# A change to a kernel

A Trainium2 kernel in raw Bass. Each change is traced through the code before it is run; then its result is given, and at the end why.

## The inputs

From the reference program:

~~~python
kernel_name = 'mk_metaformer_d1_conv_nchw256_r2_ce81ca'
~~~

The reference program's inputs, by name, type and shape:

~~~text
x: float32 [4, 128, 32, 32]
L0_conv_offset_w: float32 [27, 128, 3, 3]
L0_conv_offset_b: float32 [27]
L0_conv_dcn_w: float32 [128, 128, 3, 3]
L0_ffn_W_gat: float32 [128, 16]
L0_ffn_att_src: float32 [4, 4]
L0_ffn_att_dst: float32 [4, 4]
L0_ffn_b_gat: float32 [16]
L0_ffn_ln_gamma: float32 [16]
L0_ffn_ln_beta: float32 [16]
L0_ffn_W1: float32 [4, 128, 256]
L0_ffn_b1: float32 [4, 256]
L0_ffn_W2: float32 [4, 256, 128]
L0_ffn_b2: float32 [4, 128]
L0_ffn_edge_index: int32 [2, 524288]
~~~

## The kernel

This version passes the check below. Parts that the changes do not touch are left out, as marked.

~~~python
from contextlib import ExitStack
import concourse.bass as bass
from concourse import mybir
P = 128
ALU = mybir.AluOpType
ACT = mybir.ActivationFunctionType
AX = mybir.AxisListType
F32 = mybir.dt.float32
BF16 = mybir.dt.bfloat16
I32 = mybir.dt.int32
RMAX = bass.bass_isa.ReduceOp.max
class Steps:
# ... lines 13 to 19 left out
def metaformer(nc, x, offw, offb, dcnw, wgat, att_s, att_d, b_gat, ln_g, ln_b, w1, b1, w2, b2, edges, out,
               general_always=False):
    B, C, H, W = x.shape
# ... lines 23 to 26 left out
    K = 9
# ... lines 28 to 32 left out
    EC = edges.shape[1] // P
    EPS_C, EPS_T = 1e-6, 1e-5
    SEG = 256
    NSEG = EC // SEG
    CAP = 56
    PCAP = 16
    PICKED = 104
    OWN = 56
    REST = 96
    SUB = 10
    NSUB = NT // 4
    PC = SUB * NSUB
# ... lines 45 to 47 left out
    assert PC == OWN + REST // 4 and EC % SEG == 0 and NSEG * 2 == NT and M == LO * LO and NE == 4
    with ExitStack() as ctx:
# ... lines 50 to 57 left out
        lo_rows = nc.dram_tensor("lo_rows", [PC, P], BF16)
# ... lines 59 to 61 left out
        PH, PW = H + 2, W + 2
# ... lines 63 to 66 left out
        def late(shape):
# ... lines 68 to 71 left out
            assert late_at[0] <= B * PH * PW
# ... lines 73 to 76 left out
        arena = sb("arena", [P, 2 * EC + 2 * K * 4 * C])
        cell = arena[:, 2 * EC:].rearrange("p (u k c f) -> p u k c f", u=2, k=K, c=4)
        YI = TB * NE * C
        CELLS = 2 * EC
        assert CELLS == 2 * YI
        n_flat = n_tok[:, :, :].rearrange("p t c -> p (t c)")
        y_img = [flat.rearrange("p (i e c) -> p i e c", i=TB, e=NE) for flat in
                 (n_flat, arena[:, 0:YI], arena[:, YI:2 * YI], arena[:, CELLS:CELLS + YI])]
# ... lines 85 to 87 left out
        t_norm.append(arena[:, CELLS + YI:CELLS + YI + HW].rearrange("p (i c) -> p i c", i=TB))
        AFTER = CELLS + YI + HW
        NSC, NST = 6912, 2 * K * C
        scratch = sb("scratch", [P, NSC])
        samp = scratch[:, NSC - NST:].rearrange("p (u k c) -> p u k c", u=2, k=K)
        ident = sb("ident", [P, P])
# ... lines 94 to 106 left out
        CODES = PARTS * P
        GROUPS = NT // PARTS
        iota_i = arena[:, CELLS:CELLS + CODES].bitcast(I32)
        att_products = arena[:, CELLS + CODES:CELLS + CODES + HE]
        RING = 4
        edge_ring = scratch[:, 2048:2048 + RING * 2 * SEG].bitcast(I32).rearrange("p (r s e) -> p r s e", r=RING, s=2)
# ... lines 113 to 119 left out
        dve_gate = sb("dve_gate", [P, 64])
# ... lines 121 to 131 left out
        pairs1 = sb("pairs1", [P, NSEG * PCAP])
        pairs2 = sb("pairs2", [P, PICKED + 8])
        lost = sb("lost", [P, 2])
        pk_i = sb("pk_i", [P, 6, PC], I32)
        pk_src = sb("pk_src", [P, PC], I32)
        pk_row = sb("pk_row", [P, PC])
        pk_lo = sb("pk_lo", [P, PC], BF16)
        pk_lo_f = sb("pk_lo_f", [P, OWN])
        lo_digits = sb("lo_digits", [P // 2, P], BF16)
        pk_code = sb("pk_code", [P, PC])
        pk_hi = sb("pk_hi", [P, PC])
        pk_group = sb("pk_group", [P, PC])
        pk_void = sb("pk_void", [P, PC])
        pk_bound = sb("pk_bound", [P, 2, PC])
        pk_out = sb("pk_out", [P, 2, PC])
# ... lines 147 to 169 left out
        val = scratch[:, PAIRS:PAIRS + 2 * SUB * VAL].rearrange("p (u c v) -> p u c v", u=2, v=VAL)
        hi_hot = scratch[:, PAIRS + 2 * SUB * VAL:PAIRS + 2 * SUB * (VAL + NT)].rearrange("p (u c i) -> p u c i", u=2, i=NT)
        assert VAL + NT <= P // 2
        NR = 10
        code_hot = arena[:, AFTER:AFTER + NR * CODES].rearrange("p (r l) -> p r l", r=NR)
        assert SUB % NR == 0
        SPREAD = PAIRS + 2 * SUB * (VAL + NT)
        spread = scratch[:, SPREAD:SPREAD + NR * GROUPS * VAL].rearrange("p (r i v) -> p r i v", r=NR, i=GROUPS)
        GROUP = SPREAD + NR * GROUPS * VAL
        group_hot = scratch[:, GROUP:GROUP + 2 * SUB * GROUPS].rearrange("p (u c i) -> p u c i", u=2, i=GROUPS)
        assert GROUP + 2 * SUB * GROUPS <= 6656
        hid = scratch[:, 0:2048].rearrange("p (f t) -> p f t", f=4)
        wins_flat = scratch[:, PAIRS:PAIRS + NT * NE * NE]
        lost_to = scratch[:, PAIRS + NT * NE * NE:PAIRS + NT * NE * (NE + 2)].rearrange("p (n i e) -> p n i e", n=2, i=NT)
        sums = late([P, NT, VAL])
        dn = late([P, 6, NT, HEADS])
        DGROUPS = [(0, 4), (4, 8), (8, SUB)]
        score = late([P, NT, NE])
        gate = late([P, NT, NE])
        cmp = scratch[:, 6656:6912].rearrange("p (n i) -> p n i", n=8)
        general_i = sb("general_i", [P, 1], I32)
        GC = 8
        g_edge = sb("g_edge", [P, 2, GC], I32)
        g_int = sb("g_int", [P, 2, GC], I32)
        g_lohi = sb("g_lohi", [P, 2, GC])
        beta_mean = sb("beta_mean", [P, NE])
        act_gate = sb("act_gate", [P, 4])
        off_sb = arena[:, 0:NT * NOFF].rearrange("p (t c) -> p t c", c=NOFF)
        TK = NT * K
        OROWS = 8
        NCH = H // OROWS
        col_sums = scratch[:, NSC - 2 * OROWS * W - NOFF:NSC - NOFF].rearrange("p (u f) -> p u f", u=2)
        add_taps = scratch[:, NSC - NOFF:NSC]
        (py, px, cy, cx, hy0, hy1, hx0, hx1, mask) = (
            arena[:, NT * NOFF + n * TK:NT * NOFF + (n + 1) * TK].rearrange("p (t k) -> p t k", k=K) for n in range(9))
        (cy_i, cx_i, by_i, bx_i) = (
            arena[:, NT * NOFF + (9 + n) * TK:NT * NOFF + (10 + n) * TK].bitcast(I32).rearrange("p (t k) -> p t k", k=K)
            for n in range(4))
        at = AFTER + NR * CODES
        bigf = arena[:, at:at + NT * VAL]
        big = bigf[:, :].rearrange("p (i h f) -> p i h f", h=HEADS, f=NE + 1)
        at += NT * VAL
        rest = arena[0:32, at:at + 4 * (PICKED - OWN)]
        at += 4 * (PICKED - OWN)
        rest_top = arena[0:32, at:at + REST + 8]
        at += REST + 8
        dst_part = arena[:, at:at + 4 * NT * HEADS].rearrange("p (c h i) -> p c h i", c=4, i=NT)
# ... lines 217 to 225 stand in the diff
            bounds = []
            for k, z in ((c0 + BLOCK, 4.5), (c0 + 1, -4.5)):
                rank = k * (1.0 - 1.0 / (9.0 * k) + z / (3.0 * k ** 0.5)) ** 3
                bounds.append(min(max(int((1.0 - rank / 64.0) * GROUPS), 0), GROUPS - 1))
            return bounds[0], bounds[1] + 1
        def step_window(s):
            bounds = [window(c) for c in range(s * SUB, (s + 1) * SUB)]
            return min(b[0] for b in bounds), max(b[1] for b in bounds)
        CORNERS = 12
        BY_ACT = 7
        QUARTER = [range(0, 2), range(2, 5), range(5, 7), range(7, SUB)]
        banks = [ctx.enter_context(nc.psum_tensor(f"bank{n}", [P, 512], F32)) for n in range(8)]
        x_in = [sem(f"x_in{b}") for b in range(B)]
        w_in, offw_in = sem("w_in"), sem("offw_in")
        ident_ready, ring_ready, pad_ready, add_ready = (sem(n) for n in ("ident_ready", "ring_ready", "pad_ready",
                                                                          "add_ready"))
        cols_done, cols_copied = sem("cols_done"), sem("cols_copied")
        e_in = [sem(f"e_in{r}") for r in range(RING)]
        pool_step = sem("pool_step")
        x_turned, x_copied = sem("x_turned"), sem("x_copied")
        var_ready, root_done = sem("var_ready"), sem("root_done")
        general_known = sem("general_known")
        g_rows_in = [[sem(f"general_{n}_in{u}") for n in ("src", "dst")] for u in range(2)]
        (g_step, g_free, g_edges_in, g_idx, g_lg, g_ex, g_spread, g_used, g_sums, g_gate) = (
            sem("general_" + n) for n in ("step", "free", "edges_in", "idx", "lg", "ex", "spread", "used", "sums",
                                          "gate"))
        normed, n_turned, n_copied = sem("normed"), sem("n_turned"), sem("n_copied")
        cells_out = [sem(f"cells_out{b}") for b in range(B)]
        off_done, off_read, mask_done = sem("off_done"), sem("off_read"), sem("mask_done")
        dve = sem("dve")
        sampled = sem("sampled")
# ... lines 257 to 266 left out
        picked, rest_in, rest_picked, rest_out = (sem(n) for n in ("picked", "rest_in", "rest_picked", "rest_out"))
        lost_ready, lost_done = sem("lost_ready"), sem("lost_done")
# ... lines 269 to 271 left out
        lo_out, lo_in, lo_ready, dst_done = sem("lo_out"), [sem(f"lo_in{u}") for u in range(2)], sem("lo_ready"), sem("dst_done")
        spread_ready, spread_used = sem("spread_ready"), sem("spread_used")
# ... lines 274 to 284 left out
                  (b2_sb[:, :, :], b2.partition_broadcast(P))]
        PARAMS += [(small[:, n, :], v.partition_broadcast(P)) for n, v in enumerate(
            (att_s.rearrange("h e -> (h e)"), att_d.rearrange("h e -> (h e)"), b_gat, ln_g, ln_b))]
        @block.sync
        def _(sp):
            for b in range(B):
                sp.dma_start(chan[:, b * HW:(b + 1) * HW], x[b].rearrange("c h w -> c (h w)")).then_inc(x_in[b], 16)
            sp.wait_ge(pad_ready, 1)
            sp.dma_start(offw_sb[:, :, 0:NOFF], offw).then_inc(offw_in, 16)
            for dst, src in PARAMS:
                sp.dma_start(dst, src).then_inc(w_in, 16)
            for b in range(B):
                sp.wait_ge(normed, b + 1)
                n = b * TB
                sp.dma_start(cells[b][:, 0:C].rearrange("(i p) c -> p i c", p=P), n_tok[:, n:n + TB, :]).then_inc(cells_out[b], 16)
                sp.dma_start(cells[b][P - W:HW - W, C:2 * C].rearrange("(i p) c -> p i c", p=P), n_tok[:, n + 1:n + TB, :])\
                    .then_inc(cells_out[b], 16)
                sp.dma_start(cells[b][0:P - W, C:2 * C], n_tok[W:P, n, :]).then_inc(cells_out[b], 16)
            def segment(it):
                if it >= RING:
                    sp.wait_ge(hot_ready, it - RING + 1)
                for s in range(2):
                    sp.dma_start(edge_ring[:, it % RING, s, :],
                                 edges[s].rearrange("(p e) -> p e", p=P)[:, it * SEG:(it + 1) * SEG]).then_inc(e_in[it % RING], 16)
            def rows(b):
                sp.wait_ge(rows_ready, b + 1)
                i = slice(b * TB, (b + 1) * TB)
                r = slice(b * HW, (b + 1) * HW)
                sp.dma_start(src_rows[r, :].rearrange("(i p) c -> p i c", p=P), trow[:, i, :]).then_inc(rows_out, 16)
                sp.dma_start(dst_rows[r, :].rearrange("(i p) c -> p i c", p=P), a_dst[:, i, :]).then_inc(rows_out, 16)
            for it in range(NSEG):
# ... lines 316 to 323 stand in the diff
                    .then_inc(lo_in[p % 2], 16)
            early = OWN // SUB
            sp.wait_ge(digits_copied, 1)
# ... lines 327 to 349 stand in the diff
                digits_in(p)
            sp.wait_ge(general_known, 1)
            general = sp.value_load(general_i[0:1, 0:1], min_val=0, max_val=1)
            with sp.If(general == 1):
                with sp.Fori(0, EC // GC) as it:
                    sp.wait_ge(g_free, it + 1)
                    for s in range(2):
                        sp.dma_start(g_edge[:, s, :], edges[s].rearrange("(p e) -> p e", p=P)[:, bass.ds(it * GC, GC)])\
                            .then_inc(g_edges_in, 16)
            for g in range(NT // 4):
                sp.wait_ge(res_copied, g + 1)
                b, h = divmod(g, TB // 4)
                sp.dma_start(out[b].rearrange("c h w -> c (h w)")[:, h * 512:(h + 1) * 512],
                             chan[:, g * 512:(g + 1) * 512]).then_inc(res_out, 16)
            sp.wait_ge(res_out, 16 * (NT // 4))
        @block.gpsimd
        def _(pool):
            st = Steps(pool_step)
            st.add(nc.gpsimd.memset(ident[:, :], 0.0))
            pool.wait_ge(pool_step, st.now())
            nc.gpsimd.affine_select(out=ident[:, :], in_=ident[:, :], compare_op=ALU.not_equal, fill=1.0,
                                    base=0, pattern=[[-1, P]], channel_multiplier=1).then_inc(ident_ready, 1)
            nc.gpsimd.memset(ringed[:, :, ::PH - 1, :], 0.0)
            nc.gpsimd.memset(ringed[:, :, 1:PH - 1, ::PW - 1], 0.0).then_inc(ring_ready, 1)
            st.add(nc.gpsimd.memset(last_row[:, :], 1.0))
            pool.wait_ge(pool_step, st.now())
            st.add(nc.gpsimd.affine_select(out=last_row[:, :], in_=last_row[:, :], compare_op=ALU.is_ge, fill=0.0,
                                           base=-(P - 1), pattern=[[0, P]], channel_multiplier=1))
            st.add(nc.gpsimd.iota(iota_i[:, :], [[1, CODES]], base=0, channel_multiplier=0))
            st.add(nc.gpsimd.iota(part_i[:, 0:1], [[0, 1]], base=0, channel_multiplier=1))
            st.add(nc.gpsimd.iota(by_i, [[0, B], [P // W, TB], [1, 3], [0, 3]], base=-1, channel_multiplier=0))
            st.add(nc.gpsimd.iota(bx_i, [[0, NT], [0, 3], [1, 3]], base=-1, channel_multiplier=0))
            st.add(nc.gpsimd.iota(lanes[:, :, :], [[4, LO // 4], [1, 4]], base=0, channel_multiplier=0,
                                  allow_small_or_imprecise_dtypes=True))
            assert st.n == POOL_CONST, st.n
            for c in range(0, PC, BLOCK):
                lo, hi = window(c)
                nc.gpsimd.memset(pk_bound[:, 0, c:c + BLOCK], float(lo))
                ins = nc.gpsimd.memset(pk_bound[:, 1, c:c + BLOCK], float(hi - 1))
            ins.then_inc(bounds_ready, 1)
            for t in range(NT):
                u = t % 2
                if t % TB == 0:
                    pool.wait_ge(cells_out[t // TB], 48)
                    pool.wait_ge(sampled, t // TB + 1)
                for g in range(3):
                    if t >= 2:
                        pool.wait_ge(turned, 3 * (t - 2) + g + 1)
                    for k in range(3 * g, 3 * g + 3):
                        nc.gpsimd.indirect_dma_start(
                            cell[:, u, k, :, :].rearrange("p c f -> p (c f)"), None, squares[t // TB],
                            bass.IndirectOffsetOnAxis(ap=idx_i[:, t, k:k + 1], axis=0))\
                            .then_inc(cells_in[3 * u + g], 16)
            pool.wait_ge(amax_ready, 1)
            nc.gpsimd.partition_all_reduce(amax[:, :], amax_p[:, :], P, RMAX).then_inc(amax_done, 1)
            pool.wait_ge(rows_out, 32 * B)
            for p in range(NSUB):
                u = p % GOT
                if p == 0:
                    pool.wait_ge(pair_idx_ready, 1)
                if p * SUB < OWN <= (p + 1) * SUB - 1:
                    pool.wait_ge(pair_idx_ready, 2)
                if p >= GOT:
# ... lines 413 to 418 stand in the diff
            pool.wait_ge(lost_ready, 1)
            nc.gpsimd.partition_all_reduce(lost_all[:, :], lost[:, 0:1], P, RMAX).then_inc(lost_done, 1)
            pool.wait_ge(general_known, 1)
            general = pool.value_load(general_i[0:1, 0:1], min_val=0, max_val=1)
            with pool.If(general == 1):
                nc.gpsimd.memset(pool_gate[:, 0:2], 0.0).then_inc(g_gate, 1)
                with pool.Fori(0, EC // GC // 2) as it:
                    for u in range(2):
                        pool.wait_ge(g_idx, 2 * it + u + 1)
                        pool.wait_ge(g_gate, 2 * it + u + 1)
                        nc.gpsimd.tensor_tensor(pool_gate[:, 0:1], ident[:, 0:1], ident[:, 1:2], ALU.add).then_inc(g_gate, 1)
                        for c in range(GC):
                            nc.gpsimd.indirect_dma_start(
                                src_got[:, 0, c, :], None, src_rows[:, :],
                                bass.IndirectOffsetOnAxis(ap=src_idx[:, 0, c:c + 1], axis=0)).then_inc(g_rows_in[u][0], 16)
                            nc.gpsimd.indirect_dma_start(
                                dst_got[:, 0, c, :], None, dst_rows[:, :],
                                bass.IndirectOffsetOnAxis(ap=dst_idx[:, 0, c:c + 1], axis=0)).then_inc(g_rows_in[u][1], 16)
            pool.wait_ge(gates_ready, 1)
            for g in range(NT // 4):
                for t in range(4 * g, 4 * g + 2):
                    ins = nc.gpsimd.tensor_scalar(y_of(t)[:, 1, :], y_of(t)[:, 1, :], gate[:, t, 1:2], None, ALU.mult)
                ins.then_inc(second_weighed, 1)
        @block.tensor
        def _(pe):
            pe.wait_ge(ident_ready, 1)
            for b in range(B):
                pe.wait_ge(x_in[b], 16)
                for h in range(2):
                    g = 2 * b + h
                    if g >= 2:
                        pe.wait_ge(x_copied, g - 1)
                    for q in range(4):
                        t = 4 * g + q
                        mm = nc.tensor.transpose(banks[6 + g % 2][:, q * P:(q + 1) * P], chan[:, t * P:(t + 1) * P], ident[:, :])
# ... lines 454 to 465 left out
            for b in range(B):
                pe.wait_ge(normed, b + 1)
                for h in range(2):
# ... lines 469 to 471 left out
                    for q in range(4):
                        mm = nc.tensor.transpose(banks[2 + g % 2][:, q * P:(q + 1) * P], n_tok[:, 4 * g + q, :], ident[:, :])
                    mm.then_inc(n_turned, 1)
                pe.wait_ge(n_copied, 2 * b + 2)
                for j in range(NCH):
# ... lines 477 to 479 left out
                    for ki in range(3):
                        at = (b * PH + j * OROWS + ki) * PW
                        mm = nc.tensor.matmul(banks[m % 2][0:96, 0:OROWS * PW],
                                              offw_sb[:, 3 * ki:3 * ki + 3, :].rearrange("p k c -> p (k c)"),
                                              padded[:, at:at + OROWS * PW], start=(ki == 0), stop=(ki == 2))
# ... lines 485 to 490 left out
            def turn(m):
# ... lines 492 to 494 left out
                for j in range(3):
                    for c in range(4):
                        mm = nc.tensor.matmul(banks[m % 2][:, j * P:(j + 1) * P], cell[:, t % 2, 3 * g + j, c, :], ident[:, :],
# ... lines 498 to 526 left out
            def turn_tokens(b, h, bank):
                for q in range(4):
                    mm = nc.tensor.transpose(banks[bank][:, q * P:(q + 1) * P], t_norm[b][:, 4 * h + q, :], ident[:, :])
# ... lines 530 to 537 left out
            def up(n, f):
                s, e = divmod(n, NE)
                pe.wait_ge(t_copied, s + 1)
                if n >= 1:
                    pe.wait_ge(hid_ready, NF * (n - 1) + f + 1)
                nc.tensor.matmul(banks[4 + f][:, :], w1_sb[:, e, f * P:(f + 1) * P], chan[:, s * 512:(s + 1) * 512],
                                 start=True, stop=True).then_inc(up_done, 1)
            def down(n):
                e = n % NE
                pe.wait_ge(hid_ready, NF * n + NF)
                if n >= 1:
                    pe.wait_ge(y_ready, n)
                for q in range(4):
                    for f in range(NF):
                        mm = nc.tensor.matmul(banks[6][:, q * C:(q + 1) * C],
                                              hid[:, (n % 2) * NF + f, q * P:(q + 1) * P], w2_sb[:, e, f, :],
                                              start=(f == 0), stop=(f == NF - 1))
                mm.then_inc(down_done, 1)
            pe.wait_ge(w_att_ready, 1)
            for m in range(3 * NT):
# ... lines 558 to 563 left out
                if n >= 0 and f < NF:
                    up(n, f)
                if n >= 1 and f == NF:
                    down(n - 1)
# ... lines 568 to 579 left out
            n0 = (3 * NT - FIRST_UP) // 3 - 1
            assert (3 * NT - FIRST_UP) % 3 == 0 and n0 == 20
            down(n0)
            pe.wait_ge(pair_idx_ready, 1)
            pe.wait_ge(conv_read, NT - 1)
            early = OWN // SUB * SUB
            nc.tensor.transpose(banks[2][0:early, 0:P], pk_lo_f[:, 0:early], ident[:, :]).then_inc(digits_turned, 1)
            up(n0 + 1, 0)
            up(n0 + 1, 1)
# ... lines 589 to 598 left out
            mm.then_inc(spread_used, NR)
            down(n0 + 1)
            up(n0 + 2, 0)
            up(n0 + 2, 1)
            pe.wait_ge(hist_copied, 1)
            hv = hist_sb[:, :].rearrange("l (i h) -> l h i", h=2)
            for h in range(2):
                nc.tensor.matmul(banks[7][:, ROW:ROW + NT], fold[:, h, :], hv[:, h, :], start=(h == 0), stop=(h == 1))
            pe.wait_ge(rows_ready, B)
            nc.tensor.matmul(banks[7][:, 0:ROW], last_row[:, :], trow[:, NT - 1, :], start=True, stop=True)\
                .then_inc(last_done, 1)
            def dst_logits(p):
                pe.wait_ge(lo_ready, p + 1)
                if p == 0:
                    pe.wait_ge(last_read, 1)
                else:
                    pe.wait_ge(pair_lg, p)
                lo, hi = step_window(p)
                i0, n = NT // GROUPS * lo, NT // GROUPS * (hi - lo) * HEADS
                for g, (c0, c1) in enumerate(DGROUPS):
                    for c in range(c0, c1):
                        at = (c - c0) * P
                        mm = nc.tensor.matmul(banks[(2, 3, 7)[g]][:, at:at + n], lo_turned[:, p % 2, c, :],
                                              a_dst_heads[:, :, i0:i0 + n // HEADS], start=True, stop=True)
                    mm.then_inc(dst_done, 1)
            def add_pairs(s, u, e, last=False):
                for col in QUARTER[e]:
                    pe.wait_ge(spread_ready, SUB * s + col + 1)
                    r = (s * SUB + col) % NR
                    lo, hi = window(s * SUB + col)
                    for q in range(PARTS):
                        mm = nc.tensor.matmul(sum_part[q][:, lo * VAL:hi * VAL], code_hot[:, r, q * P:(q + 1) * P],
                                              spread[:, r, 0:hi - lo, :], start=False, stop=(last and col == SUB - 1))
                    mm.then_inc(sums_done if last and col == SUB - 1 else spread_used, 1)
            down(n0 + 2)
            up(n0 + 3, 0)
# ... lines 635 to 644 stand in the diff
                    dst_logits(p + 1)
                if n < UNITS:
                    up(n, 0)
                    up(n, 1)
                for e in range(NE):
                    if e == 3 and n < UNITS:
                        down(n)
                    add_pairs(p, p % 2, e, last=(p == NSUB - 1))
            pe.wait_ge(general_known, 1)
            general = pe.value_load(general_i[0:1, 0:1], min_val=0, max_val=1)
            with pe.If(general == 1):
                for h in range(2):
                    mm = nc.tensor.matmul(sum_part[h], zero_f[:, 0:P], zero_f[:, 0:half], start=True, stop=False)
                mm.then_inc(g_used, NR)
                with pe.Fori(0, EC // GC) as it:
                    for col in range(GC):
                        pe.wait_ge(g_spread, GC * it + col + 1)
                        for q in range(PARTS):
                            mm = nc.tensor.matmul(sum_part[q], code_hot[:, col % NR, q * P:(q + 1) * P],
                                                  spread[:, col % NR, :, :], start=False, stop=False)
                        mm.then_inc(g_used, 1)
                for h in range(2):
                    mm = nc.tensor.matmul(sum_part[h], zero_f[:, 0:P], zero_f[:, 0:half], start=False, stop=True)
                mm.then_inc(g_sums, 1)
            for g in range(NT // 4):
                pe.wait_ge(res_ready, g + 1)
                if g >= 2:
                    pe.wait_ge(res_copied, g - 1)
                pe.wait_ge(outputs_weighed, g + 1)
                pe.wait_ge(second_weighed, g + 1)
                for q in range(4):
                    t = 4 * g + q
                    parts = [x_tok[:, t, :], y_of(t)[:, 0, :], y_of(t)[:, 1, :]]
                    for n, part in enumerate(parts):
                        mm = nc.tensor.matmul(banks[4 + g % 2][:, q * P:(q + 1) * P], part, ident[:, :],
# ... lines 680 to 682 left out
        def _(ac):
# ... lines 684 to 698 left out
            def columns(b, chunks):
                for j in chunks:
# ... lines 701 to 704 left out
                    for kj in range(3):
                        rows = slice(32 * kj, 32 * kj + 32)
                        ins = nc.scalar.copy(col_sums[rows, m % 2, :].rearrange("p (y x) -> p y x", x=W),
                                             banks[m % 2][rows, 0:OROWS * PW].rearrange("p (y x) -> p y x", x=PW)
# ... lines 709 to 771 left out
            n0 = 20
            hidden(n0, 1)
            ac.wait_ge(digits_turned, 1)
            early = OWN // SUB * SUB
# ... lines 776 to 787 left out
            for n in range(n0 + 1, PAIR_UNIT):
# ... lines 789 to 791 left out
            for p in range(NSUB):
                if PAIR_UNIT + p < UNITS:
                    hidden(PAIR_UNIT + p, 0)
                    hidden(PAIR_UNIT + p, 1)
                if p < NSUB - 1:
# ... lines 797 to 806 left out
            nc.scalar.sqrt(warm[:, 0:1], ident[:, 0:1])
            root(cmp[:, 1, :], 2 * B + 1)
            nc.scalar.activation(warm[:, 1:2], ident[:, 0:1], ACT.Exp)
# ... lines 810 to 826 left out
        def _(ve):
            st = Steps(dve)
            V = nc.vector
            def done(ins):
                st.add(ins)
                ve.wait_ge(dve, st.now())
# ... lines 833 to 850 left out
            V.memset(lost[:, :], 0.0)
            V.memset(fold[:, :, :], 0.0)
            done(V.memset(dve_gate[:, :], 0.0))
            ve.wait_ge(ident_ready, 1)
            for h in range(2):
                V.tensor_tensor(fold[:, h, h * LO:(h + 1) * LO], ident[:, 0:LO], ident[:, LO:P], ALU.add)
            done(V.tensor_tensor(add_taps, ident[:, 0:NOFF], ident[:, 32:32 + NOFF], ALU.add))
            V.tensor_tensor(add_taps, add_taps, ident[:, 64:64 + NOFF], ALU.add).then_inc(add_ready, 1)
# ... lines 859 to 877 left out
            def sampling(b):
# ... lines 879 to 919 left out
                V.tensor_copy(act_gate[:, 2:3], ident[:, 0:1]).then_inc(sampled, 1)
# ... lines 921 to 927 left out
            V.tensor_copy(act_gate[:, 3:4], ident[:, 0:1]).then_inc(w_att_ready, 1)
# ... lines 929 to 962 left out
            def outputs(n):
                s, e = divmod(n, NE)
                ve.wait_ge(down_done, n + 1)
                V.tensor_tensor(y_img[s // 2][:, (s % 2) * 4:(s % 2) * 4 + 4, e, :],
                                banks[6][:, :].rearrange("p (q c) -> p q c", q=4),
                                b2_sb[:, e, :].unsqueeze(1).to_broadcast([P, 4, C]), ALU.add).then_inc(y_ready, 1)
# ... lines 969 to 975 left out
            def token_rows(b, bank):
# ... lines 977 to 984 left out
                V.tensor_copy(act_gate[:, 1:2], ident[:, 0:1]).then_inc(rows_ready, 1)
                V.tensor_copy(act_gate[:, 3:4], ident[:, 0:1]).then_inc(proj_read, 1)
# ... lines 987 to 1000 left out
            def unpack_kept(it):
# ... lines 1002 to 1004 left out
                V.tensor_tensor(lost[:, 0:1], lost[:, 0:1], kept[:, CAP:CAP + 1], ALU.max)
                V.scalar_tensor_tensor(out=lost[:, 1:2], in0=kept[:, PCAP:PCAP + 1], scalar=float(M) + 0.5,
                                       in1=lost[:, 1:2], op0=ALU.is_gt, op1=ALU.max)
                V.tensor_copy(pairs1[:, it * PCAP:(it + 1) * PCAP], kept[:, 0:PCAP])
# ... lines 1009 to 1015 left out
            def pick_pairs(tops, left, r0, n, last):
                for r in range(r0 // 8, (r0 + n) // 8):
                    top = tops[:, 8 * r:8 * r + 8]
                    done(V.max(top, left))
                    done(V.match_replace(left, top, left, 0.0))
                if last:
                    done(V.max(tops[:, r0 + n:r0 + n + 8], left))
            def turn_keys():
                key, row = turned_keys
                done(V.tensor_scalar(key, pairs1[:, :], -1.0, None, ALU.add))
                V.tensor_scalar(row, key, 12, None, ALU.arith_shift_right)
                done(V.tensor_scalar(key, key, M - 1, None, ALU.bitwise_and))
                done(V.scalar_tensor_tensor(out=pairs1[:, :], in0=key, scalar=float(M), in1=row, op0=ALU.mult, op1=ALU.add))
                done(V.scalar_tensor_tensor(out=pairs1[:, :], in0=row, scalar=0.5, in1=pairs1[:, :],
                                            op0=ALU.is_gt, op1=ALU.mult))
            def unpack(c0, c1):
                c = slice(c0, c1)
                V.tensor_scalar(pk_void[:, c], pairs2[:, c], 0.5, 64.0, ALU.is_lt, ALU.mult)
                done(V.tensor_copy(pk_i[:, 0, c], pairs2[:, c]))
                V.tensor_scalar(pk_i[:, 1, c], pk_i[:, 0, c], M - 1, None, ALU.bitwise_and)
                done(V.tensor_scalar(pk_i[:, 2, c], pk_i[:, 0, c], 12, None, ALU.arith_shift_right))
                V.tensor_scalar(pk_i[:, 3, c], pk_i[:, 2, c], P - 1, None, ALU.bitwise_and)
                V.tensor_scalar(pk_i[:, 4, c], pk_i[:, 2, c], CODES - 1, None, ALU.bitwise_and)
                V.tensor_scalar(pk_i[:, 5, c], pk_i[:, 2, c], 8, None, ALU.arith_shift_right)
                V.tensor_scalar(pk_src[:, c], pk_i[:, 1, c], -1.0, float(M - 1), ALU.mult, ALU.add)
                done(V.tensor_scalar(pk_i[:, 0, c], pk_i[:, 2, c], 7, None, ALU.arith_shift_right))
                if c0 == 0:
                    V.tensor_copy(pk_lo_f[:, c], pk_i[:, 3, c])
                done(V.tensor_copy(pk_lo[:, c], pk_i[:, 3, c]))
                V.tensor_copy(act_gate[:, 2:3], ident[:, 0:1]).then_inc(pair_idx_ready, 1)
                V.tensor_copy(pk_code[:, c], pk_i[:, 4, c])
                V.tensor_tensor(pk_group[:, c], pk_i[:, 5, c], pk_void[:, c], ALU.add)
                V.tensor_tensor(pk_hi[:, c], pk_i[:, 0, c], pk_void[:, c], ALU.add)
                ve.wait_ge(bounds_ready, 1)
                V.tensor_tensor(pk_out[:, 0, c], pk_i[:, 5, c], pk_bound[:, 0, c], ALU.is_lt)
                done(V.tensor_tensor(pk_out[:, 1, c], pk_i[:, 5, c], pk_bound[:, 1, c], ALU.is_gt))
                done(V.tensor_tensor(pk_out[:, 0, c], pk_out[:, 0, c], pk_out[:, 1, c], ALU.max))
                done(V.scalar_tensor_tensor(out=pk_out[:, 0, c], in0=pk_void[:, c], scalar=0.5, in1=pk_out[:, 0, c],
                                            op0=ALU.is_lt, op1=ALU.mult))
                done(V.tensor_reduce(lost_out[:, 0:1], pk_out[:, 0, c], AX.X, ALU.max))
                done(V.tensor_tensor(lost[:, 0:1], lost[:, 0:1], lost_out[:, 0:1], ALU.max))
# ... lines 1057 to 1085 left out
            def dst_sums(s, u):
                lo, hi = step_window(s)
                i0, i1 = NT // GROUPS * lo, NT // GROUPS * hi
                w = i1 - i0
                for g, (c0, c1) in enumerate(DGROUPS):
                    ve.wait_ge(dst_done, len(DGROUPS) * s + g + 1)
                    n = c1 - c0
                    got = banks[(2, 3, 7)[g]][:, 0:n * P].rearrange("p (c f) -> p c f", c=n)[:, :, 0:HEADS * w]
                    done(V.tensor_tensor(dst_part[:, 0:n, :, 0:w], got.rearrange("p c (h i) -> p c h i", i=w),
                                         hi_hot[:, u, c0:c1, i0:i1].unsqueeze(2).to_broadcast([P, n, HEADS, w]), ALU.mult))
                    done(V.tensor_reduce(dst_got[:, u, c0:c1, :], dst_part[:, 0:n, :, 0:w], AX.X, ALU.add))
# ... lines 1097 to 1099 left out
            def turned_digits(s):
                ve.wait_ge(lo_in[s % 2], 16 * (s // 2 + 1))
                V.tensor_scalar(lo_turned[:, s % 2, :, :].rearrange("p c n -> p (c n)"), lo_all[:, s % 2, :], part_f[:, 0:1],
                                None, ALU.is_equal).then_inc(lo_ready, 1)
            def weighted(s, u):
                ve.wait_ge(pair_ex, s + 1)
                done(messages(u, src_got[:, s % GOT, :, :], SUB))
                V.tensor_copy(act_gate[:, 1:2], ident[:, 0:1]).then_inc(pair_used, 1)
            def spreads(s, u, e):
                for col in QUARTER[e]:
                    ve.wait_ge(spread_used, SUB * s + col + 1)
# ... lines 1111 to 1143 left out
            for m in range(3 * NT):
# ... lines 1145 to 1147 left out
                if m == 0:
                    sampling(3)
                if j == 0:
                    keep(CAP // 8)
                    unpack_kept(it)
                    if it >= 1:
                        add_counts(it - 1)
                if j == 1:
                    done(V.tensor_copy(kept_lohi[:, :, :, :], kept_i[:, 1:3, :].unsqueeze(3).to_broadcast([P, 2, CAP, 4])))
                    hot(0)
                if j == 2:
                    if it > 0:
                        residual(2 * it - 1)
                    hot(1)
                if b >= 0 and m % 24 == 2:
                    token_scale(b)
                if j == 5:
                    residual(2 * it)
                if b >= 0 and m % 24 == 5:
                    token_norm(b, TB)
                if b >= 0 and m % 24 == 20:
                    token_rows(b, 7)
                if it + 1 < NSEG:
                    if j == 3:
                        edge_keys(it + 1)
                        keep(0)
                        keep(1)
                    if j == 4:
                        keep(2)
                        keep(3)
                        keep(4)
                    if j == 5:
# ... lines 1180 to 1196 stand in the diff
            V.tensor_copy(hist_sb[0:LO, :], hist_acc[0:LO, 0:LO])
            V.tensor_copy(hist_sb[LO:P, :], hist_acc[LO:P, LO:2 * LO]).then_inc(hist_copied, 1)
            outputs(n0 - 1)
            residual(NT - 1)
            token_scale(B - 1)
            hots(0, 0)
            token_inverse(B - 1)
            i = slice((B - 1) * TB, NT)
            V.scalar_tensor_tensor(out=shift[:, i], in0=mean[:, i], scalar=-1.0, in1=rstd[:, i],
# ... lines 1206 to 1235 stand in the diff
                u = p % 2
                spreads(p, u, 0)
                if p < NSUB - 1:
                    hots(p + 1, 1 - u)
                    dst_sums(p + 1, 1 - u)
# ... lines 1241 to 1247 stand in the diff
                    weighted(p + 1, 1 - u)
                if p < NSUB - 2:
# ... lines 1250 to 1259 stand in the diff
                    own_rows()
            ve.wait_ge(lost_done, 1)
            V.tensor_scalar(general_i[:, :], lost_all[:, :], 0.5, None, ALU.is_gt).then_inc(general_known, 1)
            ve.wait_ge(sums_done, 1)
            ve.wait_ge(general_known, 1)
            general = ve.value_load(general_i[0:1, 0:1], min_val=0, max_val=1)
            with ve.If(general == 1):
                V.tensor_copy(big, rows4)
                V.tensor_copy(act_gate[:, 1:2], ident[:, 0:1]).then_inc(g_free, 1)
                V.tensor_copy(act_gate[:, 2:3], ident[:, 0:1]).then_inc(g_step, 1)
                G_STEPS = 5
                with ve.Fori(0, EC // GC // 2) as it:
                    for u in range(2):
                        gs = Steps(g_step)
                        gs.base = (2 * it + u) * G_STEPS + 1
                        def step(ins):
                            gs.add(ins)
                            ve.wait_ge(g_step, gs.now())
                        ve.wait_ge(g_step, gs.now())
                        ve.wait_ge(g_edges_in, 64 * it + 32 * u + 32)
                        V.tensor_scalar(src_idx[:, 0, 0:GC], g_edge[:, 0, :], float(M - 1), None, ALU.min)
                        V.tensor_scalar(dst_idx[:, 0, 0:GC], g_edge[:, 1, :], float(M - 1), None, ALU.min).then_inc(g_idx, 1)
                        V.tensor_scalar(g_int[:, 0, :], g_edge[:, 1, :], CODES - 1, None, ALU.bitwise_and)
                        step(V.tensor_scalar(g_int[:, 1, :], g_edge[:, 1, :], 8, None, ALU.arith_shift_right))
                        step(V.tensor_copy(g_lohi[:, :, :], g_int[:, :, :]))
                        V.tensor_scalar(dve_gate[0:1, 0:1], iota_f[0:1, 0:1], 0.0, None, ALU.add).then_inc(g_free, 1)
                        ve.wait_ge(g_used, GC * (2 * it + u) + NR)
                        one_hots(group_hot[:, 0, 0:GC, :], g_lohi[:, 1, :], GC, 0, GROUPS)
                        for n in range(2):
                            ve.wait_ge(g_rows_in[u][n], 16 * GC * (it + 1))
                        exponents(step, src_got[:, 0, 0:GC, :], dst_got[:, 0, 0:GC, :], GC).then_inc(g_lg, 1)
                        ve.wait_ge(g_ex, 2 * it + u + 1)
                        step(messages(0, src_got[:, 0, 0:GC, :], GC))
                        for col in range(GC):
                            if col >= NR:
                                ve.wait_ge(g_used, GC * (2 * it + u) + col + 1)
                            spread_column(0, col, g_lohi[:, 0, col:col + 1]).then_inc(g_spread, 1)
                        assert gs.n == G_STEPS, gs.n
# ... lines 1298 to 1352 left out
            V.tensor_copy(act_gate[:, 2:3], ident[:, 0:1]).then_inc(gates_ready, 1)
# ... lines 1354 to 1384 left out
~~~

## The check

Each version is built for the chip and then run in the instruction-level simulator with its race detector on. The run must end, and the outputs must be finite and agree with the reference within bounds. A version can fail by a data race, a semaphore race, a deadlock, NaN or inf, wrong values, a read of memory that it has not written, or a refusal by the build. The simulator fills memory that was never written with NaN and refuses most reads of bytes that still belong to an earlier tile.

## Change 1, to the kernel above

~~~diff
--- before.py
+++ after.py
@@ -217,9 +217,10 @@
         turned_keys = [scratch[:, 4096 + n * SEG:4096 + (n + 1) * SEG].bitcast(I32) for n in range(2)]
         POOL_CONST = 8
         UNITS = NE * NSUB
-        PAIR_UNIT = 25
+        PAIR_UNIT = 24
         FIRST_UP = 33
         HIST_SLOTS = {3: (0, 14), 4: (14, CAP // 2)}
+        LEAD = 17
         BLOCK = 5
         def window(c):
             c0 = c // BLOCK * BLOCK
@@ -316,8 +317,11 @@
                 if it in (10, 14):
                     rows((it - 10) // 4)
                 segment(it)
-            for b in range(2, B):
-                rows(b)
+            rows(2)
+            sp.wait_ge(picked, 1)
+            for q in range(4):
+                n = PICKED - OWN
+                sp.dma_start(rest[:, q * n:(q + 1) * n], pairs2[32 * q:32 * q + 32, OWN:PICKED]).then_inc(rest_in, 16)
             def digits_in(p):
                 sp.dma_start(lo_all[:, p % 2, :],
                              lo_rows[p * SUB:(p + 1) * SUB].rearrange("c p -> (c p)").partition_broadcast(P))\
@@ -327,23 +331,16 @@
             sp.dma_start(lo_rows[0:early * SUB], lo_digits[0:early * SUB, :]).then_inc(lo_out, 16)
             sp.wait_ge(lo_out, 16)
             digits_in(0)
+            rows(3)
             digits_in(1)
-            sp.wait_ge(picked, 1)
-            for q in range(4):
-                n = PICKED - OWN
-                sp.dma_start(rest[:, q * n:(q + 1) * n], pairs2[32 * q:32 * q + 32, OWN:PICKED]).then_inc(rest_in, 16)
-            sp.wait_ge(lo_ready, 1)
-            digits_in(2)
             sp.wait_ge(rest_picked, 1)
             for q in range(4):
                 n = REST // 4
                 sp.dma_start(pairs2[32 * q:32 * q + 32, OWN:PC], rest_top[:, q * n:(q + 1) * n]).then_inc(rest_out, 16)
-            sp.wait_ge(lo_ready, 2)
-            digits_in(3)
             sp.wait_ge(pair_idx_ready, 2)
             sp.dma_start(lo_rows[early * SUB:PC].rearrange("c p -> p c"), pk_lo[:, early * SUB:PC],
                          allow_slow_non_contiguous=True).then_inc(lo_out, 16)
-            for p in range(4, NSUB):
+            for p in range(2, NSUB):
                 if p == early:
                     sp.wait_ge(lo_out, 32)
                 sp.wait_ge(lo_ready, p - 1)
@@ -413,6 +410,8 @@
                     pool.wait_ge(pair_used, p - GOT + 1)
                 for c in range(SUB):
                     j = p * SUB + c
+                    if j >= LEAD:
+                        pool.wait_ge(spread_used, NR + j - LEAD + 1)
                     nc.gpsimd.indirect_dma_start(
                         src_got[:, u, c, :], None, src_rows[:, :],
                         bass.IndirectOffsetOnAxis(ap=pk_src[:, j:j + 1], axis=0)).then_inc(pair_in[u], 16)
@@ -635,10 +634,7 @@
             up(n0 + 3, 1)
             dst_logits(0)
             down(n0 + 3)
-            up(n0 + 4, 0)
-            up(n0 + 4, 1)
-            down(n0 + 4)
-            assert n0 + 5 == PAIR_UNIT
+            assert n0 + 4 == PAIR_UNIT
             for p in range(NSUB):
                 n = PAIR_UNIT + p
                 if p < NSUB - 1:
@@ -1180,17 +1176,21 @@
                         keep(5)
                         keep(6)
                 else:
+                    if j == 2:
+                        turn_keys()
                     if j == 3:
-                        turn_keys()
-                        pick_pairs(pairs2, pairs1[:, :], 0, 8, False)
+                        pick_pairs(pairs2, pairs1[:, :], 0, 32, False)
                     if j == 4:
-                        pick_pairs(pairs2, pairs1[:, :], 8, 24, False)
+                        pick_pairs(pairs2, pairs1[:, :], 32, 32, False)
                     if j == 5:
-                        pick_pairs(pairs2, pairs1[:, :], 32, OWN - 32, False)
+                        pick_pairs(pairs2, pairs1[:, :], 64, PICKED - 64, True)
                 n, late_out = divmod(m - FIRST_UP - 8, 3)
                 if n >= 0 and late_out == 0:
                     outputs(n)
             n0 = 20
+            V.tensor_scalar(lost[:, 0:1], lost[:, 0:1], lost[:, 1:2], None, ALU.max)
+            done(V.tensor_copy(dve_gate[:, 1:2], ident[:, 0:1]))
+            V.tensor_tensor(lost[:, 0:1], lost[:, 0:1], pairs2[:, PICKED:PICKED + 1], ALU.max).then_inc(picked, 1)
             unpack(0, OWN)
             add_counts(NSEG - 1)
             ve.wait_ge(hist_read, NSEG)
@@ -1206,30 +1206,29 @@
                                    op0=ALU.mult, op1=ALU.mult).then_inc(shift_ready, 1)
             token_norm(B - 1, 4)
             outputs(n0)
-            pick_pairs(pairs2, pairs1[:, :], OWN, 16, False)
+            ve.wait_ge(rest_in, 64)
+            pick_pairs(rest_top, rest, 0, 40, False)
             token_rows(B - 1, 3)
             V.tensor_reduce(amax_p[:, :], trow[:, :, 0:HEADS].rearrange("p i h -> p h i"), AX.X, ALU.max)\
                 .then_inc(amax_ready, 1)
             V.tensor_copy(a_dst_heads[:, :, :], a_dst[:, :, :].rearrange("p i h -> p h i"))
+            turned_digits(0)
+            pick_pairs(rest_top, rest, 40, 16, False)
             outputs(n0 + 1)
-            turned_digits(0)
-            pick_pairs(pairs2, pairs1[:, :], OWN + 16, PICKED - OWN - 16, True)
-            V.tensor_scalar(lost[:, 0:1], lost[:, 0:1], lost[:, 1:2], None, ALU.max)
-            done(V.tensor_copy(dve_gate[:, 1:2], ident[:, 0:1]))
-            V.tensor_tensor(lost[:, 0:1], lost[:, 0:1], pairs2[:, PICKED:PICKED + 1], ALU.max).then_inc(picked, 1)
             ve.wait_ge(last_done, 1)
             V.tensor_copy(count[:, :], banks[7][:, ROW:ROW + NT])
             V.tensor_copy(last_tok[:, :], banks[7][:, 0:ROW]).then_inc(last_read, 1)
+            pick_pairs(rest_top, rest, 56, 40, True)
+            done(V.tensor_tensor(lost[0:32, 0:1], lost[0:32, 0:1], rest_top[:, REST:REST + 1], ALU.max))
+            V.tensor_copy(act_gate[:, 1:2], ident[:, 0:1]).then_inc(rest_picked, 1)
             outputs(n0 + 2)
             turned_digits(1)
-            ve.wait_ge(rest_in, 64)
-            pick_pairs(rest_top, rest, 0, 40, False)
-            outputs(n0 + 3)
+            dst_sums(0, 0)
+            ve.wait_ge(rest_out, 64)
+            unpack(OWN, PC)
+            V.tensor_scalar(lost[:, 0:1], lost[:, 0:1], 1.0 if general_always else 0.0, None, ALU.add)\
+                .then_inc(lost_ready, 1)
             ve.wait_ge(amax_done, 1)
-            dst_sums(0, 0)
-            pick_pairs(rest_top, rest, 40, 56, True)
-            done(V.tensor_tensor(lost[0:32, 0:1], lost[0:32, 0:1], rest_top[:, REST:REST + 1], ALU.max))
-            V.tensor_copy(act_gate[:, 1:2], ident[:, 0:1]).then_inc(rest_picked, 1)
             logits(0, 0)
             weighted(0, 0)
             for p in range(NSUB):
@@ -1241,7 +1240,7 @@
                 spreads(p, u, 1)
                 if p < NSUB - 1:
                     logits(p + 1, 1 - u)
-                if PAIR_UNIT + p <= UNITS:
+                if 0 < p and PAIR_UNIT + p <= UNITS:
                     outputs(PAIR_UNIT + p - 1)
                 spreads(p, u, 2)
                 if p < NSUB - 1:
@@ -1250,10 +1249,7 @@
                     turned_digits(p + 2)
                 spreads(p, u, 3)
                 if p == 0:
-                    ve.wait_ge(rest_out, 64)
-                    unpack(OWN, PC)
-                    V.tensor_scalar(lost[:, 0:1], lost[:, 0:1], 1.0 if general_always else 0.0, None, ALU.add)\
-                        .then_inc(lost_ready, 1)
+                    outputs(n0 + 3)
                 if p == 1:
                     own_logits()
                 if p == 6:
~~~

### Trace

1. Hunks in order.
- Constants: `PAIR_UNIT` 25 to 24, new `LEAD = 17`.
- SP: `rows(3)` moves behind `digits_in(0)`. The `picked` wait and the `rest` loads move ahead of the digit traffic. `digits_in(2)` and `digits_in(3)` join the loop `range(2, NSUB)`.
- Pool: a `spread_used` wait before each pair gather with `j >= LEAD`.
- PE: `up(n0 + 4, ...)` and `down(n0 + 4)` are removed (banks 4, 5, 6).
- DVE main loop: `turn_keys` moves to j == 2. All 104 picks now run at j == 3, 4, 5, and `picked` is raised right after the loop.
- DVE middle: the `rest_top` picks, `dst_sums(0, 0)`, `unpack(OWN, PC)` and `lost_ready` move earlier, and `outputs(n0 + 3)` leaves.
- DVE pair loop: `outputs` gains the guard `0 < p`, and p == 0 ends with `outputs(n0 + 3)`.

2. Sizes. `NSUB = NT // 4`, and chan holds B*HW = NT*P tokens. PC = 80 = 10*NSUB gives NSUB = 8 and NT = 32. UNITS = 4*8 = 32, so the units are 0 to 31. `NSEG * 2 == NT` gives NSEG = 16 and EC = 4096.

3. Picks. Ranges 0..32, 32..64 and 64..104 make 13 rounds of eight, and `last` writes pairs2[104:112], inside PICKED + 8 = 112 columns. `turn_keys` at j == 2 reads `pairs1`, whose last part `unpack_kept(15)` writes at j == 0, earlier on the same queue. The last lines of `unpack_kept` are left out. `turned_keys` sits in scratch at 4096..4608, above `edge_ring` (2048..4096) and below `samp`, which starts at 6912 - 2304 = 4608 for C = 128. Other users of that span are partly in omitted lines.

4. Can the new pool wait block for ever? Gather j needs `spread_used` >= 10 + j - 16, meaning columns 0..j-17 consumed. PE gives the first 10 with `mm.then_inc(spread_used, NR)`.
- First: j = 17 needs 11, so column 0.
- For `logits(1)`, the last gather is j = 19, needing column 2. DVE runs `spreads(0, u, 0)` (columns 0, 1) and `spreads(0, u, 1)` (columns 2 to 4) before `logits(1)`.
- Middle: p = 3 needs j = 49, column 32, spread in quarter 1 of step 3.
- Last: j = 79 needs column 62, in quarter 1 of step 6, before `logits(7)`.

PE consumes those in `add_pairs` with e = 0 and 1, ahead of its `down` at e == 3. There is no cycle here.

5. SP against DVE. `rest_in` depends only on `picked`, raised before DVE waits for 64. `digits_in(0)` depends on `digits_copied`, which follows `pair_idx_ready` 1. `rows(3)` waits for `token_rows(B - 1, 3)`, which DVE runs before `turned_digits(0)`. `digits_in(1)` follows without a wait. `rest_picked` is raised after `pick_pairs(rest_top, rest, 56, 40, True)`; then `rest_out` reaches 64 and `unpack(OWN, PC)` raises `pair_idx_ready` to 2. `digits_in(2)` needs `lo_ready` 1, already given, and `turned_digits(2)` comes only in p = 0. At p = 5, `lo_out` 32 covers the second write of `lo_rows`. This chain moves forward.

6. Does the early `rest` load meet live cells? With PARTS = 2, `rest` starts at 15872 + NT*VAL, inside `cell` slot u = 1 (12800..17408), which t = 31 uses. Before the change, `picked` came after `residual(NT - 1)`; now it comes before. DVE has seen `outputs(18)`, so PE's `down(18)` at m = 92, and `residual(30)`. Whether the convolution of token 30 is issued behind `turn(95)` stands in omitted lines, as do the DVE waits per m. A race between SP's write of `rest` and PE's read of that slot is possible and remains open on the printed lines.

7. PE and DVE units at the pair loop. PE runs `down(22)`, `up(23)`, `dst_logits(0)`, `down(23)`, then `up(24)` and `down(24)` in p = 0. `down(24)` waits for `y_ready` 24, so for `outputs(23)`. DVE runs that after `spreads(0, u, 3)`, whose waits 8 to 10 are met by the initial NR. PE's `dst_logits(1)` needs `pair_lg` 1 and `lo_ready` 2, both raised before the DVE loop. Thus p = 0 completes. Bank 6 is protected by `if n >= 1: pe.wait_ge(y_ready, n)`.

8. Middle and last trips. At p = 3 PE does `down(27)`, needing `outputs(26)`; DVE at p = 3 calls `outputs(24 + 3 - 1)` = 26 before quarter 2. At p = 7 PE does `up(31)` and, at e == 3, `down(31)`, needing `y_ready` 31, so `outputs(30)`. DVE at p = 7 calls `outputs(30)`. No wait blocks.

9. Who then calls `outputs(31)`? The DVE calls are: main loop up to `outputs(18)` (m = 95 gives divmod(54, 3) = 18, 0), `outputs(19)`, 20, 21, 22, then 23 in p = 0, then 24..30 for p = 1..7. Before the change, `PAIR_UNIT + p - 1` ran 24..31. The number of trips stayed eight, but the first is now spent on unit 23, so unit 31 has no call. After the loop the printed text goes straight to `ve.wait_ge(lost_done, 1)`. The omitted later lines are unchanged; a call there would have had to repeat unit 31 in the passing version, whose loop already reached it.

10. Effect. Unit 31 is s = 7, e = 3: `outputs` would write `y_img[3][:, 4:8, 3, :]`, from `banks[6]` plus `b2_sb`. That image is arena[CELLS:CELLS + YI], earlier filled by gathered cells and the iota codes, so the bytes are written and probably finite. Down-projection 31 stays in bank 6. The last four token tiles combine expert 3 from stale cell data, weighted by its gate. Tokens that route to expert 3 get a wrong result. The printed consumers wait on `gates_ready` and `outputs_weighed`; whether a hidden wait counts `y_ready` to 32 is not shown.

11. Other moves. `dst_sums(0, 0)` now precedes `amax_done`, but it waits on `dst_done` and reads only banks 2, 3, 7, `hi_hot` and its own `dst_part`, and `hots(0, 0)` ran earlier. `lost` receives its `rest_top` term and the second unpack's term before `lost_ready`. Overwriting pairs2[56:80] follows `rest_picked`, after `rest_in` completed the reads. These close.

12. Weighing. The missing `outputs(31)` holds on every schedule by the printed calls and should give finite wrong values in the last 512 tokens. The early `rest` write over slot u = 1 is a possible race that would be met sooner, but its ordering rests on unseen lines. A hang from a hidden `y_ready` count is less likely. The forecast is wrong values.

Verdict before the run: it gives wrong values (chance of passing: 9 in 100).

### Result

The version failed with a data race.

~~~text
RaceCondition: Single-core race (core 0)
WRITE(arena) without proper synchronization with prior op READ(arena) which is PE instruction #2262, but this WRITE is only synchronized with PE instructions through #2211. The current op is SDMA packets on HWDGE queue of SP (qSPDynamicHW) engines 0,1,2,3,4,5,6,7,8,9,10,11,12,13,14,15 (#67 on engine 0).
Prior Instruction I-4507 :  PE Matmult out=[dt.float32@bank1_set+128:[[512, 128], [1, 128]]] in=[dt.float32@ident_set:[[128, 128], [1, 128]], dt.float32@arena_set+16512:[[17408, 128], [1, 128]]] start_tensor_calc=False stop_tensor_calc=False is_transpose=True tile_size=(128, 128) tile_position=(0, 0) 
Current Instruction I-140 :  SP DMACopy wait:S[picked]>=1 out=[dt.float32@arena_set+16512:[[17408, 32], [1, 48]]] in=[dt.float32@pairs2_set+56:[[112, 32], [1, 48]]] queue=qSPDynamicHW mode=Copy oob_is_err=True cce_op=AluOpType.bypass single_packet=False ant_dge_precooked=False  update:S[rest_in]+=16
~~~

## Trying a fix

Step 6 found it: `picked` now releases SP's write of `rest` (arena column 16512, slot u = 1, k = 7) unordered with PE's bank1 read, hence `turn(95)`. SP must wait for the 96th `turned`, as Pool already counts it. Step 9's missing `outputs(31)` is mended too.

~~~diff
--- before.py
+++ after.py
@@ -320,4 +320,5 @@
             rows(2)
             sp.wait_ge(picked, 1)
+            sp.wait_ge(turned, 3 * NT)
             for q in range(4):
                 n = PICKED - OWN
@@ -1255,4 +1256,5 @@
                 if p == 6:
                     own_rows()
+            outputs(UNITS - 1)
             ve.wait_ge(lost_done, 1)
             V.tensor_scalar(general_i[:, :], lost_all[:, :], 0.5, None, ALU.is_gt).then_inc(general_known, 1)
~~~

Pool's waits imply one `turned` per turn, so 96 likely orders the load behind every cell read; PE reaches it without SP's later work. `outputs(31)` follows `outputs(30)` and the last spreads, so `down(31)` can finish and no wait closes a cycle. The risk is a further hazard among left-out lines, such as a scratch reuse that the early stop hid. Passing is more likely than not. Chance of passing: 76 in 100.

The patched version passed the check.

The patched version passed with both mends together, neither tested alone, in the simulator and not on a chip. It does not show that `outputs(31)` was missing: no printed line calls it after the change, but a left-out call bounded by `PAIR_UNIT` could. The wait cures the race and gives up the overlap of the `rest` load with the last turns. "as Pool already counts it" goes too far: Pool's waits stop at `turned` 90. The 96 extends their formula to a left-out increment, a guess that the run bears out. Placing `rest` and `rest_top` in bytes outside `cell` that are free at that time would remove the same race.

## Why change 1 failed

The rule is to order a write behind every earlier read and write of the same bytes; the Trainium skill's overview calls unsynchronised access a real hazard, so a chip could turn pair keys instead of cells. Before, `picked` followed `outputs(n0 + 1)`, whose `down` PE issues after all turns; matmuls complete in program order. A second rule, apart from the reported failure: when a loop's first unit shifts, check that every unit still has its call.

The trace in hindsight. Step 6 reached the right buffers, token and early signal, then left the race "open on the printed lines", and step 12 ranked it below wrong values. It treated hidden per-m waits as possible protection. The printed order was stronger evidence: `residual(2*it)` ends at token 30, `outputs(n)` ends at unit 18, whose `down(18)` PE issues at m = 92, and `residual(NT - 1)` stands after `picked`. Step 6 named only that last call as the old protection and did not compute the firmer one, `outputs(n0 + 1)`. The message adds what the left-out value of `VAL` kept from it: `rest` starts at column 16512, in k = 7, which belongs to the last group of the slot. Step 9 rightly found no printed call for unit 31, but it dismissed the left-out lines too firmly: a call bounded by `PAIR_UNIT` need not have repeated unit 31 in the passing version. The patched version adds a call; the wrong values forecast for its absence were never seen in a run.

To carry over. When a signal that starts a DMA moves earlier, work out the destination's address and every older view of those bytes, then find the last access through those views and check that the waits ahead of the signal, or ahead of the DMA itself, cover it. If the printed waits stop short of it, treat the race as a leading candidate even where other lines are left out.
